# A change to a kernel

A Trainium2 kernel in raw Bass. Each change is traced through the code before it is run; then its result is given, and at the end why.

## The inputs

From the reference program:

~~~python
kernel_name = 'mk_adj_preln_d2_adj_256_02dfce'
_drawn_inputs = setup_inputs
def setup_inputs(seed: int = 0):
    np.random.seed(seed)
    _w = jnp.asarray
    def _rec_inputs():
        import jax
        import jax.numpy as jnp
        _gk = jax.random.key(seed)
        x = -0.000929 + 1 * jax.random.normal(jax.random.fold_in(_gk, 1), (8192, 256), jnp.float32)
        _a = jax.random.bernoulli(jax.random.fold_in(_gk, 2), 0.000488281, (8192, 8192))
        _a = jnp.logical_or(_a, jnp.swapaxes(_a, -1, -2))
        _a = jnp.logical_or(_a, jnp.eye(8192, dtype=bool))
        adj = _a.astype(jnp.int32)
        return x, adj
    x, adj = _rec_inputs()
    def _L0_gnn_setup():
        import jax, jax.numpy as jnp
        import numpy as np
        NEG_INF = -1000000000.0
        LEAKY_SLOPE = 0.2
        key = jax.random.key(seed)
        k1, k2, k3, k4 = jax.random.split(key, 4)
        N, F_IN, F_OUT = (4096, 256, 256)
        h = jax.random.normal(k1, (N, F_IN), dtype=jnp.float32)
        adj = jax.random.randint(k2, (N, N), 0, 2, dtype=jnp.int32)
        W = jax.random.normal(k3, (F_IN, F_OUT), dtype=jnp.float32) / np.sqrt(F_IN)
        a = jax.random.normal(k4, (2 * F_OUT,), dtype=jnp.float32) / np.sqrt(2 * F_OUT)
        return {'h': h, 'adj': adj, 'W': W, 'a': a}
    _L0_gnn_all = _L0_gnn_setup()
    _L0_gnn_in = {k: v for k, v in _L0_gnn_all.items() if k in ('W', 'a', )}
    del _L0_gnn_all
    def _L1_gnn_setup():
        import jax, jax.numpy as jnp
        import numpy as np
        N, D = (8192, 256)
        NEG_BIG = -9000000000000000.0
        key = jax.random.key(seed)
        k1, k2, k3 = jax.random.split(key, 3)
        h = jax.random.normal(k1, (N, D), dtype=jnp.float32)
        adj = jax.random.randint(k2, (N, N), 0, 2, dtype=jnp.int32)
        bound = np.sqrt(6.0 / (2 * D + 1)).astype(np.float32)
        a = jax.random.uniform(k3, (2 * D, 1), dtype=jnp.float32, minval=-bound, maxval=bound)
        return {'h': h, 'adj': adj, 'a': a}
    _L1_gnn_all = _L1_gnn_setup()
    _L1_gnn_in = {k: v for k, v in _L1_gnn_all.items() if k in ('a', )}
    del _L1_gnn_all
    return {
        "x": x,
        "adj": adj,
        "L0_gnn_W": _L0_gnn_in["W"],
        "L0_gnn_a": _L0_gnn_in["a"],
        "L1_gnn_a": _L1_gnn_in["a"],
    }
def setup_inputs(seed=0):
    import zlib
    import numpy as np
    out = dict(_drawn_inputs(seed))
    spreads = {}
    factors = {}
    for name, (base, spread) in spreads.items():
        noise = np.random.default_rng([zlib.crc32(name.encode()), seed]).standard_normal(out[name].shape)
        drawn = base * np.exp(spread * noise) if base else spread * noise
        out[name] = jnp.asarray(drawn.astype(out[name].dtype))
    for name, factor in factors.items():
        out[name] = (out[name] * factor).astype(out[name].dtype)
    return out
~~~

## The kernel

This version passes the check below. Parts that the changes do not touch are left out, as marked.

~~~python
import concourse.bass as bass
from concourse import mybir
from contextlib import ExitStack
import math
EDGE = 0.000488281
MOST = 24
ND = 18
def slot_counts(n, tiles, rows):
    p = 2 * EDGE - EDGE * EDGE
    chance = [math.exp(math.lgamma(n) - math.lgamma(k + 1) - math.lgamma(n - k) + k * math.log(p)
                       + (n - 1 - k) * math.log(1 - p)) for k in range(MOST)]
    counts = []
    for m in range(tiles):
        c = 1
        while c < MOST - 1:
            above = max(0.0, 1.0 - math.fsum(chance[:c + 1]))
            r = tiles * rows
            if r * above + 4 * math.sqrt(r * above * (1 - above)) + 1 <= rows * m:
                break
            c += 1
        counts.append(c)
    return counts
def word_place(t, blocks):
    k, q = divmod(t // 2, blocks)
    return q, (k & 1) * 4 + (k & 2) + k // 4, t % 2
def two_layer_graph_attention(nc, x, adj, w0, a0, a1, key_pos, ident, tri, caps, row_ids, self_pos, out):
    f32, f16 = mybir.dt.float32, mybir.dt.float16
    u16, i32 = mybir.dt.uint16, mybir.dt.int32
    f8, f8e5 = mybir.dt.float8e4, mybir.dt.float8e5
    bf16 = mybir.dt.bfloat16
    ALU = mybir.AluOpType
    ACT = mybir.ActivationFunctionType
    AX = mybir.AxisListType
    RMAX = bass.bass_isa.ReduceOp.max
    P = 128
    N, D = x.shape
    T = N // P
    EPS = 1e-5
    SLOPE0 = 0.2
    SLOPE1 = 0.01
    VS = 2048.0
    BITS = 16
    WPB = P // BITS
    HALF = BITS // 2
    PAIR = 0x0101
    ROW = D + 2
    DV = D + 1
    Q = 4
    QC = N // Q
    QB = QC // P
    XC = 8
    EDGES = [0, 2, XC // 2] + list(range(XC, N // P + 1, XC))
    NCH = len(EDGES) - 1
    TAKE = 24
    XB = 4
    LAG = 5
    XL = 1
    UN = 4
    VU = 16
    NPK = 4
    PKL = 3
    NX = 4
    SP0 = ND
    NS = T - SP0
    assert NS % 2 == 0 and UN == NX == NPK
    KW = 16
    NK = N // KW
    HK = NK // 2
    HT = 16
    KT = 2 * HT
    SLOTS = MOST
    DEG, OWN, H1S, H2S, RSTD, NMR, SELF = range(SLOTS, SLOTS + 7)
    REC = SLOTS + 7
    KC = 20
    KC0 = 2
    NOTHING = -1e30
    SORT = NS + 2
    GROUPS = 8
    GW = N // GROUPS // 4
    BQ = N // BITS // P
    ROUNDS = 3
    pk_d = nc.dram_tensor("packed_adj", (T, P, T * WPB), u16).ap()
    x1_d = nc.dram_tensor("x_after_layer0", (T, P, D), f32).ap()
    h_d = nc.dram_tensor("h_of_layer1", (N + 1, ROW), f32).ap()
    h_by = h_d[1:N + 1, :].rearrange("(q p b) c -> q b p c", q=BQ, p=P, b=BITS)
    def place(t):
        return word_place(t, BQ)
    def h_rows(t):
        q, i, h = place(t)
        return h_by[q, i + HALF * h, :, :]
    rec_d = nc.dram_tensor("sorted_records", (NS * P, REC + D), f32).ap()
    h1_d = nc.dram_tensor("h1_row", (T, P), f32).ap()
    x_v = x.rearrange("(m p h) d -> p m h d", p=P, h=2)
    adj_v = adj.rearrange("(m p h) n -> m h p n", p=P, h=2)
    out_v = out.rearrange("(m p h) d -> p m h d", p=P, h=2)
    outer = ExitStack()
    with outer:
        banks = outer.enter_context(nc.psum_tensor("banks", [P, 8, 512], f32))
        bank = [banks[:, i, :] for i in range(8)]
        h1all = outer.enter_context(nc.sbuf_tensor("h1all", [P, T], f32))
        h2all = outer.enter_context(nc.sbuf_tensor("h2all", [P, T], f32))
        rec = outer.enter_context(nc.sbuf_tensor("rec", [P, NS, REC], i32))
        rec_f = rec[:, :, :].bitcast(f32)
        capv = outer.enter_context(nc.sbuf_tensor("capv", [P, NS], f32))
        cnt = outer.enter_context(nc.sbuf_tensor("cnt", [P, NS], f32))
        full = outer.enter_context(nc.sbuf_tensor("full", [P, 4], f32))
        idf = outer.enter_context(nc.sbuf_tensor("idf", [P, P], f32))
        ctx = ExitStack()
        with ctx:
            def sb(name, shape, dt):
                return ctx.enter_context(nc.sbuf_tensor(name, shape, dt))
            def sem(name):
                return ctx.enter_context(nc.semaphore(name))
            SH = 4
            HV = sb("HV", [P, T + SH, ROW], f32)
            H = HV[:, SH:T + SH, :]
            V0 = HV[:, 0:T, :].bitcast(f16).rearrange("p t (s c) -> p t s c", s=2)
            adj_i = sb("adj_i", [P, Q, QC], i32)
            adj_f = sb("adj_f", [P, 2, N], f8)
            adjT = sb("adjT", [P, 2, HALF, BQ * P], u16)
            adjT_h = adjT[:, :, :, :].bitcast(f8).rearrange("p b i (q r h) -> p b i q r h", q=BQ, h=2)
            pk = sb("pk", [P, NPK, BQ * P], u16)
            idb = sb("idb", [P, P], bf16)
            w_sb = sb("w_sb", [P, 2, DV], f32)
            first = sb("first", [P, D], f32)
            arow = first[:, 0:D]
            a1row = sb("a1row", [P, 2, D], f32)
            HVf = HV[:, :, :].rearrange("p t c -> p (t c)")
            scores = HV[:, SH - 1:SH - 1 + T, DV]
            st = sb("st", [P, XC, 6], f32)
            mv = sb("mv", [P, T, 2], f32)
            std = sb("std", [P, T], f32)
            rstd = sb("rstd", [P, T], f32)
            nmr = sb("nmr", [P, T], f32)
            rmax = sb("rmax", [P, 1], f32)
            Mb = sb("Mb", [P, 1], f32)
            nM = sb("nM", [P, 1], f32)
            p0 = sb("p0", [P, T], f32)
            p0s = sb("p0s", [P, T], f32)
            junk = sb("junk", [P, D], f32)
            eps = sb("eps", [P, 1], f32)
            xt = sb("xt", [P, NX, D], f32)
            x1 = sb("x1", [P, NX, D], f32)
            hh = sb("hh", [P, NX, ROW], f32)
            rden = sb("rden", [P, 2], f32)
            hT = sb("hT", [P, 2, 2, P], f32)
            ysb = sb("ysb", [P, D], f32)
            lr = sb("lr", [P, D], f32)
            st1 = sb("st1", [P, 6], f32)
            keypos = sb("keypos", [P, NK], f32)
            fold4 = sb("fold4", [P, 2, 4 * GW], i32)
            fold2 = sb("fold2", [P, 2 * GW], i32)
            fold1 = sb("fold1", [P, 2, 2, GW], i32)
            tail = HV[:, T:T + SH, :].rearrange("p a b -> p (a b)")
            kraw = tail[:, 0:NK]
            khi = tail[:, NK:NK + UN * KT].rearrange("p (u s) -> p u s", u=UN)
            ki = tail[:, NK + UN * KT:NK + 2 * UN * KT].rearrange("p (u s) -> p u s", u=UN).bitcast(i32)
            ktop = sb("ktop", [P, UN, KT], f32)
# ... lines 159 to 163 left out
            kbase = ktop
            kc = sb("kc", [P, UN, ROUNDS, KT], f32)
            fl = sb("fl", [P, 4], f32)
            cnt8 = sb("cnt8", [P, UN], f32)
            trib = sb("trib", [P, 2 * P], f16)
            own = sb("own", [P, NS], i32)
            selfpos = sb("selfpos", [P, NS], f32)
            selff = sb("selff", [P, NS], f32)
            low = tail.bitcast(f16)
            over = low[:, 0:(KC + 1) * NS].rearrange("p (k m) -> p k m", k=KC + 1)
            scanb = low[:, (KC + 1) * NS:(2 * KC + 1) * NS].rearrange("p (k m) -> p k m", k=KC)
            scana = w_sb[:, :, :].rearrange("p c n -> p (c n)").bitcast(f16)[:, 0:KC * NS]\
                .rearrange("p (k m) -> p k m", k=KC)
            member = hT[:, :, :, :].rearrange("p b c n -> p (b c n)").bitcast(f16)[:, 0:KC * NS]\
                .rearrange("p (k m) -> p k m", k=KC)
            prod = tail[:, 0:KC * NS].rearrange("p (k m) -> p k m", k=KC)
            xr = sb("xr", [P, SH, REC + D], f32)
            sums2 = sb("sums2", [P, 2, KC], f16)
            pbs = sb("pbs", [P, KC], f32)
            rsum = sb("rsum", [P, NS], f32)
            rank = sb("rank", [P, NS], i32)
            fence = sb("fence", [P, 2], f32)
            mv1 = sb("mv1", [P, 2], f32)
            h12 = sb("h12", [P, 2], f32)
            std1 = sb("std1", [P, 1], f32)
            rstd1 = sb("rstd1", [P, T], f32)
            nmr1 = sb("nmr1", [P, T], f32)
            h1T = fold4[0:T, 0, 0:P].bitcast(f32)
            turned = [banks[:, i, 0:BQ * P // 2] for i in range(2)]
            acc = [bank[2], bank[3]]
            tps = [bank[4], bank[5]]
            wps = [bank[3], bank[6], bank[7]]
            kps = [bank[6], bank[7]]
            const_in = sem("const_in")
            w_in = sem("w_in")
            warm = sem("warm")
            x_in = [sem(f"x_in{i}") for i in range(XB)]
            adj_in = [sem(f"adj_in{i}") for i in range(Q)]
            xt_in = [sem(f"xt_in{i}") for i in range(NX)]
            ones_set = sem("ones_set")
            ucol_ready = sem("ucol_ready")
            st_ready = sem("st_ready")
            mv_ready = sem("mv_ready")
            std_ready = sem("std_ready")
            rstd_ready = sem("rstd_ready")
            nmr_ready = sem("nmr_ready")
            h_ready = sem("h_ready")
            hT_ready = sem("hT_ready")
            proj_ready = sem("proj_ready")
            wh_ready = sem("wh_ready")
            rmax_ready = sem("rmax_ready")
            M_ready = sem("M_ready")
            nM_ready = sem("nM_ready")
            p0_ready = sem("p0_ready")
            p0s_ready = sem("p0s_ready")
            vhi_ready = sem("vhi_ready")
            v0_ready = sem("v0_ready")
            conv_done = sem("conv_done")
            quarters_seen = sem("quarters_seen")
            masks_due = sem("masks_due")
            idb_ready = sem("idb_ready")
            words_ps = sem("words_ps")
            pk_ready = sem("pk_ready")
            pk_out = [sem(f"pk_out{i}") for i in range(NPK)]
            adjT_ready = sem("adjT_ready")
            acc_ready = sem("acc_ready")
            rden_ready = sem("rden_ready")
            tr_ready = sem("tr_ready")
            ysb_ready = sem("ysb_ready")
            lr_ready = sem("lr_ready")
            x1_ready = sem("x1_ready")
            st1_ready = sem("st1_ready")
            mv1_ready = sem("mv1_ready")
            std1_ready = sem("std1_ready")
            rstd1_ready = sem("rstd1_ready")
            nmr1_ready = sem("nmr1_ready")
            hh_ready = sem("hh_ready")
            h12_ready = sem("h12_ready")
            h12_kept = sem("h12_kept")
            adj_read = sem("adj_read")
            fold_ready = sem("fold_ready")
            keys_ready = sem("keys_ready")
            top_ready = sem("top_ready")
            dec_ready = sem("dec_ready")
            c24_ready = sem("c24_ready")
            dummy_set = sem("dummy_set")
            dummy_out = sem("dummy_out")
            hh_ones = sem("hh_ones")
            sort_ready = sem("sort_ready")
            totals_ready = sem("totals_ready")
            rank_ps = sem("rank_ps")
            rank_ready = sem("rank_ready")
            rec_copied = sem("rec_copied")
            rec_in = sem("rec_in")
            h1T_ps = sem("h1T_ps")
            h1T_sb = sem("h1T_sb")
            h1_out = sem("h1_out")
            x1_out = [sem(f"x1_out{i}") for i in range(NX)]
            xs_in = [sem(f"xs_in{i}") for i in range(SH)]
            xs_out = [sem(f"xs_out{i}") for i in range(SH)]
            hh_out = [sem(f"hh_out{i}") for i in range(NX)]
            block = ctx.enter_context(nc.Block())
            SPARSE, DENSE = SP0, -NS
            CONVERTS = list(range(T - 2 * Q * 4 - 4, T - 4, 4))
            FOLDS = {CONVERTS[Q - 1] + 3: 0, CONVERTS[2 * Q - 1] + 3: 1}
            def offset(t):
                return SPARSE if t < NS else DENSE
            @block.sync
            def _(sp):
                def load_chunk(c):
                    if c >= XB:
                        sp.wait_ge(x_in[c % XB], c // XB * 32)
                    for h in range(2):
                        sp.dma_start(H[:, EDGES[c] + h:EDGES[c + 1]:2, 0:D],
                                     x_v[:, EDGES[c] // 2:EDGES[c + 1] // 2, h, :]).then_inc(x_in[c % XB], 16)
                load_chunk(0)
                sp.dma_start(w_sb[:, :, 1:DV], w0.rearrange("(c p) n -> p c n", p=P)).then_inc(w_in, 16)
                sp.dma_start(arow, a0[D:2 * D].rearrange("(o n) -> o n", o=1)
                             .partition_broadcast(P)).then_inc(w_in, 16)
                sp.dma_start(idf[:, :], ident).then_inc(w_in, 16)
                for c in range(1, NCH):
                    load_chunk(c)
                sp.dma_start(a1row[:, :, :], a1.rearrange("(o s n) b -> o s (n b)", o=1, s=2)
                             .partition_broadcast(P)).then_inc(const_in, 16)
                sp.dma_start(keypos[:, :], key_pos.rearrange("(o n) -> o n", o=1).partition_broadcast(P))\
                    .then_inc(const_in, 16)
                sp.dma_start(trib[:, :], tri).then_inc(const_in, 16)
                sp.dma_start(capv[:, :], caps.rearrange("(o n) -> o n", o=1).partition_broadcast(P))\
                    .then_inc(const_in, 16)
                sp.dma_start(own[:, :], row_ids).then_inc(const_in, 16)
                sp.dma_start(selfpos[:, :], self_pos).then_inc(const_in, 16)
                sp.wait_ge(dummy_set, 2)
                sp.dma_start(h_d[0:1, :], hh[0:1, 0, :]).then_inc(dummy_out, 16)
                sp.wait_ge(hh_ones, 1)
                def load(t, off, quarters, first):
                    for q in quarters:
                        if not first:
                            sp.wait_ge(conv_done, t * Q - Q + q + 1)
                        sp.dma_start(adj_i[:, q, :], adj_v[(t + off) // 2, (t + off) % 2, :, q * QC:(q + 1) * QC])\
                            .then_inc(adj_in[q], 16)
                def load_x(t, off, b, first):
                    if not first:
                        sp.wait_ge(x1_ready, t - NX + 1)
                    sp.dma_start(xt[:, b, :], x_v[:, (t + off) // 2, (t + off) % 2, :]).then_inc(xt_in[b], 16)
                def store_words(t, off, pb):
                    sp.wait_ge(pk_ready, t + 1)
                    sp.dma_start(pk_d[t + off, :, :], pk[:, pb, :]).then_inc(pk_out[pb], 16)
                def store_x1(t, off, b):
                    sp.wait_ge(x1_ready, t + 1)
                    sp.dma_start(x1_d[bass.ds(t + off, 1), :, :].rearrange("o p n -> p (o n)"),
                                 x1[:, b, :]).then_inc(x1_out[b], 16)
                def store_h(t, off, b):
                    sp.wait_ge(h12_kept, 3 * t + 3)
                    sp.dma_start(h_rows(t + off), hh[:, b, :]).then_inc(hh_out[b], 16)
                def whole(t):
                    if t < T:
                        load(t, offset(t), range(0, 1), t == 0)
                    if PKL <= t < T + PKL:
                        store_words(t - PKL, offset(t - PKL), (t - PKL) % NPK)
                    if t < T:
                        load(t, offset(t), range(1, 2), t == 0)
                    if LAG <= t:
                        store_x1(t - LAG, offset(t - LAG), (t - LAG) % NX)
                    if XL <= t < T + XL:
                        load_x(t - XL, offset(t - XL), (t - XL) % NX, t - XL < NX)
                    if LAG + 1 <= t:
                        store_h(t - LAG - 1, offset(t - LAG - 1), (t - LAG - 1) % NX)
                    if t < T:
                        load(t, offset(t), range(2, Q), t == 0)
                for t in range(T + XL):
                    whole(t)
                for i in range(SH):
                    sp.wait_ge(xs_out[i], 16 * len(range(i, NS, SH)))
                sp.dma_start(rec_f[:, :, :], rec_d[:, 0:REC].rearrange("(m p) c -> p m c", p=P)).then_inc(rec_in, 16)
                for t in range(T + XL, T + LAG):
                    whole(t)
                sp.wait_ge(h1T_sb, 1)
                sp.dma_start(h1_d, h1T).then_inc(h1_out, 16)
                store_h(T - 1, DENSE, NX - 1)
                sp.wait_ge(rec_in, 16)
                sp.wait_ge(h1_out, 16)
                for b in range(NPK):
                    sp.wait_ge(pk_out[b], 16 * (T // NPK))
                for b in range(NX):
                    sp.wait_ge(x1_out[b], 16 * (T // NX))
                    sp.wait_ge(hh_out[b], 16 * (T // NX))
            @block.gpsimd
            def _(pool):
                nc.gpsimd.memset(eps[:, :], EPS).then_inc(ones_set, 1)
                nc.gpsimd.memset(hh[0:1, 0, 0:DV], 0.0).then_inc(dummy_set, 1)
                nc.gpsimd.memset(hh[0:1, 0, DV:ROW], NOTHING).then_inc(dummy_set, 1)
                nc.gpsimd.memset(HV[:, SH:T + SH, D:ROW], 1.0).then_inc(ones_set, 1)
                pool.wait_ge(dummy_out, 16)
                nc.gpsimd.memset(hh[:, :, D:DV], 1.0).then_inc(hh_ones, 1)
                pool.wait_ge(rmax_ready, 1)
                nc.gpsimd.partition_all_reduce(Mb[:, :], rmax[:, :], P, RMAX).then_inc(M_ready, 1)
                pool.wait_ge(rank_ready, 1)
                def copy_record(m):
                    nc.gpsimd.tensor_copy(xr[:, m % SH, 0:REC], rec_f[:, m, :]).then_inc(rec_copied, 1)
                def order(m):
                    pool.wait_ge(xs_in[m % SH], 16 * (m // SH + 1))
                    pool.wait_ge(rec_copied, m + 1)
                    pool.indirect_dma_start(rec_d, bass.IndirectOffsetOnAxis(ap=rank[:, m:m + 1], axis=0),
                                            xr[:, m % SH, :], None).then_inc(xs_out[m % SH], 16)
                for m in range(NS):
                    if m >= SH:
                        pool.wait_ge(xs_out[m % SH], 16 * (m // SH))
                    pool.wait_ge(x1_out[m % NX], 16 * (m // NX + 1))
                    pool.dma_start(xr[:, m % SH, REC:REC + D], x1_d[SP0 + m, :, :]).then_inc(xs_in[m % SH], 16)
                    copy_record(m)
                    if m >= 2:
                        order(m - 2)
                order(NS - 2)
                order(NS - 1)
                for i in range(SH):
                    pool.wait_ge(xs_out[i], 16 * len(range(i, NS, SH)))
            @block.scalar
            def _(act):
                def convert(t, b, qs, first):
                    for q in qs:
                        act.wait_ge(adj_in[q], (t + 1) * 16)
                        if not first and q == qs[0]:
                            act.wait_ge(adj_read, t - 1)
                        act.sem_inc(quarters_seen, 1)
                        nc.scalar.activation(adj_f[:, b, q * QC:(q + 1) * QC], adj_i[:, q, :],
                                             ACT.Copy, scale=2.0, saturate=False).then_inc(conv_done, 1)
                def roots(c):
                    act.wait_ge(mv_ready, EDGES[c + 1])
                    nc.scalar.activation(std[:, EDGES[c]:EDGES[c + 1]], mv[:, EDGES[c]:EDGES[c + 1], 1],
                                         ACT.Sqrt, bias=eps[:, :]).then_inc(std_ready, 1)
                def copy_hT(t):
                    act.wait_ge(tr_ready, t + 1)
                    if t >= 2:
                        act.wait_ge(proj_ready, t - 1)
                    nc.scalar.activation(hT[:, t % 2, :, :].rearrange("p c n -> p (c n)"),
                                         tps[t % 2][:, 0:D], ACT.Copy).then_inc(hT_ready, 1)
                def relus(c):
                    act.wait_ge(nmr_ready, c + 1)
                    for t in range(EDGES[c], EDGES[c + 1]):
                        nc.scalar.activation(H[:, t, 0:D], H[:, t, 0:D], ACT.Relu,
                                             scale=rstd[:, t:t + 1],
                                             bias=nmr[:, t:t + 1]).then_inc(h_ready, 1)
                        if t >= 2:
                            copy_hT(t - 2)
                        if t in CONVERTS:
                            k = CONVERTS.index(t)
                            convert(k // Q, k // Q, [k % Q], True)
                act.wait_ge(ones_set, 1)
                nc.scalar.activation(std1[:, :], eps[:, :], ACT.Sqrt, bias=eps[:, :]).then_inc(warm, 1)
                roots(0)
                relus(0)
                roots(1)
                for c in range(2, NCH):
                    roots(c)
                    if c == NCH - 1:
                        act.wait_ge(warm, 1)
                        nc.scalar.activation(std1[:, :], eps[:, :], ACT.Exp).then_inc(warm, 1)
                    relus(c - 1)
                relus(NCH - 1)
                copy_hT(T - 2)
                copy_hT(T - 1)
                def copy_words(t, b, pb, reuse):
                    act.wait_ge(words_ps, t + 1)
                    if reuse is not None:
                        act.wait_ge(pk_out[pb], reuse)
                    nc.scalar.activation(pk[:, pb, :], turned[b].bitcast(u16), ACT.Copy).then_inc(pk_ready, 1)
                for t in range(2):
                    copy_words(t, t, t, None)
                act.wait_ge(wh_ready, T)
                act.wait_ge(nM_ready, 1)
                nc.scalar.activation(p0[:, :], scores, ACT.Exp, bias=nM[:, :]).then_inc(p0_ready, 1)
                act.wait_ge(p0s_ready, 1)
                def weigh(t, first):
                    if not first:
                        act.wait_ge(v0_ready, t - SH + 1)
                    nc.scalar.activation(V0[:, t, 0, 0:DV], H[:, t, 0:DV], ACT.Copy,
                                         scale=p0s[:, bass.ds(t, 1)]).then_inc(vhi_ready, 1)
                for t in range(SH):
                    weigh(t, True)
                for t in range(SH, VU):
                    weigh(t, False)
                with act.Fori(1, T // VU) as k:
                    for j in range(VU):
                        weigh(k * VU + j, False)
                def roots1(t):
                    act.wait_ge(mv1_ready, t + 1)
                    nc.scalar.activation(std1[:, :], mv1[:, 1:2], ACT.Sqrt, bias=eps[:, :])\
                        .then_inc(std1_ready, 1)
                def finish(t, b):
                    act.wait_ge(nmr1_ready, t + 1)
                    nc.scalar.activation(hh[:, b, 0:D], x1[:, b, :], ACT.Relu,
                                         scale=rstd1[:, bass.ds(t, 1)],
                                         bias=nmr1[:, bass.ds(t, 1)]).then_inc(hh_ready, 1)
                def copy_sums(t, b):
                    act.wait_ge(rden_ready, t + 1)
                    if t is not 0:
                        act.wait_ge(lr_ready, t)
                    nc.scalar.activation(ysb[:, :], acc[b][:, 0:D], ACT.Copy, scale=rden[:, b:b + 1])\
                        .then_inc(ysb_ready, 1)
                def step(t, j, reuse, pk_reuse, converts=True, words=True):
                    if converts:
                        convert(t + 3, (j + 1) % 2, range(0, 1), False)
                    if words:
                        copy_words(t + 1, (j + 1) % 2, (j + 1) % NPK, pk_reuse)
                    copy_sums(t - 1, (j - 1) % 2)
                    if converts:
                        convert(t + 3, (j + 1) % 2, range(1, Q // 2), False)
                    roots1(t - 1)
                    if converts:
                        convert(t + 3, (j + 1) % 2, range(Q // 2, Q - 1), False)
                    if reuse is not None:
                        act.wait_ge(hh_out[(j - 1) % NX], reuse)
                    finish(t - 1, (j - 1) % NX)
                    if converts:
                        convert(t + 3, (j + 1) % 2, range(Q - 1, Q), False)
                convert(2, 0, range(0, Q), False)
                convert(3, 1, range(0, Q // 2), False)
                copy_words(2, 0, 2, None)
                convert(3, 1, range(Q // 2, Q), False)
                act.wait_ge(hh_ones, 1)
                for t in range(1, 2 * NX):
                    step(t, t % NX, 16 if t > NX else None, 16 * ((t + 1) // NPK) or None, words=t > 1)
                with act.Fori(2, T // NX - 1) as k:
                    for j in range(NX):
                        step(k * NX + j, j, k * 16 - 16 if j == 0 else k * 16, k * 16 + 16 * ((j + 1) // NPK))
                last = T // NX - 1
                for j in range(NX):
                    t = last * NX + j
                    step(t, j, 16 * (last - 1) if j == 0 else 16 * last, 16 * ((t + 1) // NPK),
                         t + 3 < T, t + 1 < T)
                copy_sums(T - 1, 1)
                roots1(T - 1)
                act.wait_ge(hh_out[NX - 1], 16 * last)
                finish(T - 1, NX - 1)
            @block.vector
            def _(dve):
                def score_columns():
                    dve.wait_ge(w_in, 16 * 3)
                    nc.vector.tensor_copy(idb[:, :], idf[:, :]).then_inc(idb_ready, 1)
                    for c in range(2):
                        nc.vector.tensor_tensor_reduce(out=junk[:, :], in0=w_sb[:, c, 1:DV], in1=arow,
                                                       scale=1.0, scalar=0.0, op0=ALU.mult, op1=ALU.add,
                                                       accum_out=w_sb[:, c, 0:1]).then_inc(ucol_ready, 1)
                        dve.wait_ge(ucol_ready, c + 1)
                def take_wh(t):
                    dve.wait_ge(proj_ready, t + 1)
                    at = (SH + t) * ROW
                    nc.vector.tensor_copy(HVf[:, at - 1:at + D], wps[t % 3][:, 0:DV]).then_inc(wh_ready, 1)
                def statistics(c):
                    dve.wait_ge(x_in[c % XB], 32 * (c // XB + 1))
                    if c:
                        dve.wait_ge(mv_ready, EDGES[c])
                    for t in range(EDGES[c], EDGES[c + 1]):
                        nc.vector.bn_stats(st[:, t % XC, :], H[:, t, 0:D]).then_inc(st_ready, 1)
                        if t >= TAKE:
                            take_wh(t - TAKE)
                    for t in range(EDGES[c], EDGES[c + 1]):
                        dve.wait_ge(st_ready, t + 1)
                        nc.vector.bn_aggr(mv[:, t, :], st[:, t % XC, :]).then_inc(mv_ready, 1)
                def scales(c):
                    cs = slice(EDGES[c], EDGES[c + 1])
                    dve.wait_ge(std_ready, c + 1)
                    nc.vector.reciprocal(rstd[:, cs], std[:, cs]).then_inc(rstd_ready, 1)
                    dve.wait_ge(mv_ready, EDGES[c + 1])
                    dve.wait_ge(rstd_ready, c + 1)
                    nc.vector.scalar_tensor_tensor(nmr[:, cs], mv[:, cs, 0], -1.0, rstd[:, cs],
                                                   ALU.mult, ALU.mult).then_inc(nmr_ready, 1)
                statistics(0)
                scales(0)
                score_columns()
                statistics(1)
                scales(1)
                dve.wait_ge(ones_set, 2)
                for c in range(2, NCH):
                    statistics(c)
                    if c > 2:
                        scales(c - 1)
                def fold(t, b, part):
                    whole = adj_f[:, b, :].bitcast(i32)
                    four, one = fold4[:, b, :], fold1[:, b, :, :]
                    if part == 0:
                        dve.wait_ge(conv_done, t * Q + Q)
                        nc.vector.scalar_tensor_tensor(four, whole[:, 0:4 * GW], 1, whole[:, 4 * GW:8 * GW],
                                                       ALU.logical_shift_right, ALU.bitwise_or)\
                            .then_inc(adj_read, 1)
                    elif part == 1:
                        dve.wait_ge(adj_read, t + 1)
                        nc.vector.scalar_tensor_tensor(fold2[:, :], four[:, 0:2 * GW], 2, four[:, 2 * GW:4 * GW],
                                                       ALU.logical_shift_right, ALU.bitwise_or)\
                            .then_inc(fold_ready, 1)
                    elif part == 2:
                        dve.wait_ge(fold_ready, t * 3 + 1)
                        nc.vector.tensor_scalar(one[:, 0, :], fold2[:, 0:GW], 3, None, ALU.logical_shift_right)\
                            .then_inc(fold_ready, 1)
                    else:
                        dve.wait_ge(fold_ready, t * 3 + 2)
                        nc.vector.scalar_tensor_tensor(one[:, 1, :], fold2[:, GW:2 * GW], 1, one[:, 0, :],
                                                       ALU.logical_shift_left, ALU.bitwise_or)\
                            .then_inc(fold_ready, 1)
                def make_keys(t, b):
                    dve.wait_ge(fold_ready, t * 3 + 3)
                    nc.vector.tensor_tensor(kraw, fold1[:, b, 1, :].bitcast(u16), keypos[:, :], ALU.add)\
                        .then_inc(keys_ready, 1)
                def unpack(t, b, pb):
                    dve.wait_ge(pk_ready, t + 1)
                    for i in range(HALF):
                        if i <= 6:
                            last = nc.vector.tensor_scalar(adjT[:, b, i, :], pk[:, pb, :], PAIR << i, 6 - i,
                                                           ALU.bitwise_and, ALU.logical_shift_left)
                        else:
                            last = nc.vector.tensor_scalar(adjT[:, b, i, :], pk[:, pb, :], PAIR << i, i - 6,
                                                           ALU.bitwise_and, ALU.logical_shift_right)
                    last.then_inc(adjT_ready, 1)
                for t in range(T - TAKE, T - TAKE + XC - 2):
                    take_wh(t)
                    if t in FOLDS:
                        for part in range(4):
                            fold(FOLDS[t], FOLDS[t], part)
                scales(NCH - 1)
                for t in range(T - TAKE + XC - 2, T):
                    take_wh(t)
                    if t in FOLDS:
                        for part in range(4):
                            fold(FOLDS[t], FOLDS[t], part)
                dve.wait_ge(wh_ready, T)
                nc.vector.reduce_max(rmax[:, :], scores, AX.X).then_inc(rmax_ready, 1)
                nc.vector.memset(full[:, :], 0.0)
                nc.vector.memset(fl[:, :], 0.0)
                unpack(0, 0, 0)
                unpack(1, 1, 1)
                dve.wait_ge(M_ready, 1)
                nc.vector.tensor_scalar(nM[:, :], Mb[:, :], -1.0, None, ALU.mult).then_inc(nM_ready, 1)
                dve.wait_ge(p0_ready, 1)
                nc.vector.tensor_scalar(p0s[:, :], p0[:, :], VS, None, ALU.mult).then_inc(p0s_ready, 1)
                with dve.Fori(0, T // VU) as k:
                    for j in range(VU):
                        t = k * VU + j
                        dve.wait_ge(vhi_ready, t + 1)
                        nc.vector.scalar_tensor_tensor(V0[:, t, 1, 0:DV], H[:, t, 0:DV],
                                                       p0s[:, bass.ds(t, 1)], V0[:, t, 0, 0:DV],
                                                       ALU.mult, ALU.subtract).then_inc(v0_ready, 1)
                def normalise(t, b):
                    dve.wait_ge(acc_ready, t + 1)
                    nc.vector.reciprocal(rden[:, b:b + 1], acc[b][:, D:DV]).then_inc(rden_ready, 1)
                def keep_dots(t, off, b):
                    nc.vector.tensor_copy(h1all[:, bass.ds(t + off, 1)], h12[:, 0:1]).then_inc(h12_kept, 1)
                    nc.vector.tensor_copy(h2all[:, bass.ds(t + off, 1)], h12[:, 1:2]).then_inc(h12_kept, 1)
                    nc.vector.tensor_copy(hh[:, b, DV:ROW], h12[:, 1:2]).then_inc(h12_kept, 1)
                def add_x(t, b, n_in, reuse, kept, off):
                    dve.wait_ge(ysb_ready, t + 1)
                    nc.vector.scalar_tensor_tensor(lr[:, :], ysb[:, :], SLOPE0, ysb[:, :], ALU.mult,
                                                   ALU.max).then_inc(lr_ready, 1)
                    dve.wait_ge(lr_ready, t + 1)
                    dve.wait_ge(xt_in[b], n_in)
                    if reuse is not None:
                        dve.wait_ge(x1_out[b], reuse)
                    nc.vector.tensor_tensor(x1[:, b, :], lr[:, :], xt[:, b, :], ALU.add)\
                        .then_inc(x1_ready, 1)
                    dve.wait_ge(x1_ready, t + 1)
                    nc.vector.bn_stats(st1[:, :], x1[:, b, :]).then_inc(st1_ready, 1)
                    dve.wait_ge(st1_ready, t + 1)
                    if kept is not None:
                        keep_dots(t - 1, off, (b - 1) % NX)
                    nc.vector.bn_aggr(mv1[:, :], st1[:, :]).then_inc(mv1_ready, 1)
                def scale_h(t):
                    dve.wait_ge(std1_ready, t + 1)
                    nc.vector.reciprocal(rstd1[:, t:t + 1], std1[:, :]).then_inc(rstd1_ready, 1)
                    dve.wait_ge(mv1_ready, t + 1)
                    dve.wait_ge(rstd1_ready, t + 1)
                    nc.vector.scalar_tensor_tensor(nmr1[:, t:t + 1], mv1[:, 0:1], -1.0, rstd1[:, t:t + 1],
                                                   ALU.mult, ALU.mult).then_inc(nmr1_ready, 1)
                def dots(t, b, kept):
                    dve.wait_ge(hh_ready, t + 1)
                    if kept is not None:
                        dve.wait_ge(h12_kept, kept)
                    for s in range(2):
                        nc.vector.tensor_tensor_reduce(out=junk[:, :], in0=hh[:, b, 0:D],
                                                       in1=a1row[:, s, :], scale=1.0, scalar=0.0,
                                                       op0=ALU.mult, op1=ALU.add,
                                                       accum_out=h12[:, s:s + 1])\
                            .then_inc(h12_ready, 1)
                        dve.wait_ge(h12_ready, 2 * t + s + 1)
# ... lines 646 to 665 left out
                BITS_OPS = 13 + 5 * ROUNDS
                PER = BITS_OPS + 1
                def lists(e):
                    return min(UN, NS - e * UN)
                def decode_bits(e):
                    n = [0]
                    def done(instruction):
                        n[0] += 1
                        instruction.then_inc(dec_ready, 1)
                        dve.wait_ge(dec_ready, e * PER + n[0])
# ... lines 676 to 719 left out
                def decode_end(e):
                    u = lists(e)
                    dve.wait_ge(c24_ready, (e * UN + u) * 5)
                    nc.vector.tensor_copy(rec[:, e * UN:e * UN + u, 0:SLOTS], c24[:, 0:u, :])
                    nc.vector.tensor_copy(cnt[:, e * UN:e * UN + u], cnt8[:, 0:u])
                    nc.vector.tensor_tensor(full[:, :], full[:, :], fl[:, :], ALU.max)\
                        .then_inc(dec_ready, 1)
                    dve.wait_ge(dec_ready, e * PER + PER)
                def decode(e, j):
                    if j == 0:
                        decode_bits(e)
                    decode_list(e, j)
                    if j == lists(e) - 1:
                        decode_end(e)
# ... lines 734 to 754 left out
                def counts(t):
                    return (16 * ((t - 1) // NX + 1), 16 * ((t - 1) // NX) or None, 3 * (t - 1) or None,
                            offset(t - 2))
                SCAN = [1 << i for i in range((NS - 1).bit_length())]
# ... lines 759 to 774 left out
                def sort_scan():
                    src = member
                    for i, d in enumerate(SCAN):
                        dst = (scanb, scana)[i % 2]
                        nc.vector.tensor_copy(dst[:, :, 0:d], src[:, :, 0:d]).then_inc(sort_ready, 1)
                        nc.vector.tensor_tensor(dst[:, :, d:NS], src[:, :, d:NS], src[:, :, 0:NS - d], ALU.add)\
                            .then_inc(sort_ready, 1)
                        dve.wait_ge(sort_ready, KC + 4 + 2 * (i + 1))
                        src = dst
# ... lines 784 to 833 left out
                def transpose_h(t):
                    pe.wait_ge(h_ready, t + 1)
                    if t >= 2:
                        pe.wait_ge(hT_ready, t - 1)
                    for c in range(2):
                        last = nc.tensor.transpose(tps[t % 2][:, c * P:(c + 1) * P],
                                                   H[:, t, c * P:(c + 1) * P], idf[:, :])
                    last.then_inc(tr_ready, 1)
# ... lines 842 to 907 left out
        G = 3
        NGD = SP0 // G
        AGAIN = T - -(-(T - SP0) // (2 * G)) * (2 * G)
        SHIFT = AGAIN - NGD * G
        NG = NGD + (T - AGAIN) // G
        assert AGAIN >= 0 and NGD % 2 == 0 and SHIFT % 2 == 0
        GC = G * P
        CB = 4
        NC = T // CB
        C = NGD * NC
        HS = 8
        UB = 2
        NU = NC // UB
        HB = CB // 2
        AN = 4
        RB = 2 * AN
        BIG = 2.0 ** 100
        BS = 6
        NBUF = 4
        LEAD = 3
        FIRST = 1.25
        HEAD = 0.25
        OUT_LAG = 5
        NOUT = 6
        NACC = 3
# ... lines 933 to 946 left out
        def lead_of(q):
            return sum(1 for b in begin if b < q + LEAD) if q < len(row) else len(batch)
        def ended(q):
            if q == len(row):
                return NS
            return sum(1 for m in range(NS - 1) if q > at[m + 1] + min(3, slots[m + 1] - 1))
        ctx = ExitStack()
        with ctx:
            def sb(name, shape, dt):
                return ctx.enter_context(nc.sbuf_tensor(name, shape, dt))
            def sem(name):
                return ctx.enter_context(nc.semaphore(name))
# ... lines 959 to 1046 left out
                def load_words(g, half, shift=0):
                    at = half * (T // 2 * WPB)
                    sp.dma_start(pkg[:, half, :, :],
                                 pk_d[bass.ds(g * G + shift, G), :, at:at + T // 2 * WPB]
                                 .rearrange("g p n -> p g n")).then_inc(pkg_in[half], 16)
                def load_h1(g, b, shift=0):
                    sp.dma_start(h1bc[:, b, :], h1_d[bass.ds(g * G + shift, G), :]
                                 .rearrange("g p -> (g p)").rearrange("(o n) -> o n", o=1)
                                 .partition_broadcast(P)).then_inc(h1bc_in[b], 16)
# ... lines 1056 to 1063 left out
                def load_rows(m):
                    if m >= NOUT:
                        sp.wait_ge(so_out[m % NOUT], m // NOUT * 16)
                    sp.dma_start(sout[:, m % NOUT, :], rec_d[m * P:(m + 1) * P, REC:REC + D]).then_inc(x1s_in[m % NOUT], 16)
                def load_x1(g, shift=0):
                    sp.dma_start(x1g[:, :, :], x1_d[bass.ds(g * G + shift, G), :, :]
                                 .rearrange("g p n -> p g n")).then_inc(x1g_in, 16)
                def store_out(k, b, shift=0):
                    sp.wait_ge(o_ready, k * (2 * G) + (b * G + G))
                    for i in range(G):
                        sp.dma_start(out_v[:, bass.ds(k * G + (b + shift // 2 + (b + i) // 2), 1), (b + i) % 2, :]
                                     .rearrange("p o d -> p (o d)"), x1g[:, i, :]).then_inc(o_out, 16)
                def stored(k, b):
                    sp.wait_ge(o_out, k * (32 * G) + 16 * G * (b + 1))
                def next_words(g, half, shift=0):
                    sp.wait_ge(bits_ready, g * NU + (half + 1) * (NU // 2))
                    load_words(g + 1, half, shift)
                def next_h1(g, b, shift=0):
                    sp.wait_ge(sign_ready, (g * NC + NC) * 2)
                    load_h1(g + 2, b, shift)
# ... lines 1084 to 1146 left out
                def scatter(m):
                    pool.wait_ge(so_ready, m + 1)
                    pool.indirect_dma_start(
                        out, bass.IndirectOffsetOnAxis(ap=rec[:, m, OWN:OWN + 1], axis=0),
                        sout[:, m % NOUT, :], None).then_inc(so_out[m % NOUT], 16)
# ... lines 1152 to 1175 left out
                def high_halves(t, j, n_in):
                    act.wait_ge(h_in[j // 2], n_in)
                    for s, V in ((0, Vp), (1, Vn)):
                        nc.scalar.activation(V[:, t, 0, :], hs[:, j, :], ACT.Copy,
                                             scale=Es[:, s, tiles[t]:tiles[t] + 1]).then_inc(vhi1_ready, 1)
                def signs(u, n, g2, c, h, reuse):
                    if reuse:
                        act.wait_ge(unit_used, u - RB + 1)
                        act.sem_inc(halves_seen, 1)
                    for jb in range(h * HB, (h + 1) * HB):
                        j = c * CB + jb
                        i = nc.scalar.activation(adjn_b[:, c % AN, jb // 2, :, jb % 2], h1bc[:, g2, :], ACT.Relu,
                                                 scale=-BIG, bias=nh2[:, tiles[j]:tiles[j] + 1], saturate=False)
                    i.then_inc(sign_ready, 1)
                def scale_sums(g, first):
                    act.wait_ge(fac_ready, g * 2 + 2)
                    if not first:
                        act.wait_ge(o_ready, g * G)
                    for i in range(G):
                        nc.scalar.activation(evn[:, i, :], bank[2 * i + 1][:, 0:D], ACT.Copy,
                                             scale=fac[:, 1, i:i + 1]).then_inc(evn_ready, 1)
                def weights(k):
                    m, s0, s1 = batch[k]
                    act.wait_ge(gat_in[k % NBUF], 16 * fills[k])
                    if k >= 2:
                        act.wait_ge(w8_ready, k - 1)
                    for i, scale in ((0, 1.0), (1, SLOPE1)):
                        nc.scalar.activation(e8[:, k % 2, i, 0:s1 - s0], gat[:, k % NBUF, 0:s1 - s0, DV],
                                             ACT.Exp, scale=scale, bias=hb[:, i, m:m + 1]).then_inc(e8_ready, 1)
                def self_row(m):
                    if m >= NACC:
                        act.wait_ge(so_ready, m - NACC + 1)
                    act.wait_ge(x1s_in[m % NOUT], 16 * (m // NOUT + 1))
                    nc.scalar.activation(sacc[:, m % NACC, 0, 0:D], sout[:, m % NOUT, :], ACT.Relu,
                                         scale=wself[:, 1, m:m + 1], bias=wself[:, 2, m:m + 1])\
                        .then_inc(self_added, 1)
                    nc.scalar.activation(sacc[:, m % NACC, 0, D:DV], wself[:, 0, m:m + 1], ACT.Copy)\
                        .then_inc(self_added, 1)
                def weigh(k0, k1):
                    for k in range(k0, k1):
                        if batch[k][1] == 0:
                            self_row(batch[k][0])
                        weights(k)
                def halves(c):
                    for j in range(CB):
                        t = c * CB + j
                        high_halves(t, t % HS, t // HS * 32 + 32)
                def signs_of(n):
                    if n % NC == 0:
                        act.wait_ge(h1bc_in[n // NC % 2], 16 * (n // NC // 2 + 1))
                    for h in range(2):
                        signs(2 * n + h, n, n // NC % 2, n % NC, h, 2 * n + h >= RB)
# ... lines 1228 to 1253 left out
                    def dense(g, g2, n_in, tail):
                        act.wait_ge(h1bc_in[g2], n_in)
                        for c in range(NC):
                            for h in range(2):
                                signs((g * NC + c) * 2 + h, g * NC + c, g2, c, h, True)
                            if c == 0 and tail:
                                scale_sums(g - 1, False)
# ... lines 1261 to 1317 left out
                def low_halves(t, j):
                    for s, V in ((0, Vp), (1, Vn)):
                        dve.wait_ge(vhi1_ready, 2 * t + s + 1)
                        nc.vector.scalar_tensor_tensor(V[:, t, 1, :], hs[:, j, :],
                                                       Es[:, s, tiles[t]:tiles[t] + 1], V[:, t, 0, :],
                                                       ALU.mult, ALU.subtract).then_inc(v_ready, 1)
# ... lines 1324 to 1340 left out
                def masks(c):
                    at = c % UB * (CB // 2)
                    return (adjp[:, c // UB % 2, at:at + CB // 2, :].rearrange("p i r -> p (i r)").bitcast(i32),
                            adjn[:, c % AN, :, :].rearrange("p i r -> p (i r)").bitcast(i32))
                def negatives(n, g, c):
                    both, part = masks(c)
                    if c % UB == 0:
                        dve.wait_ge(bits_ready, g * NU + c // UB + 1)
                    dve.wait_ge(sign_ready, n * 2 + 2)
                    nc.vector.scalar_tensor_tensor(part, both, 0, part, ALU.logical_shift_right, ALU.bitwise_and)\
                        .then_inc(neg_ready, 1)
                def positives(n, c):
                    both, part = masks(c)
                    dve.wait_ge(neg_ready, n + 1)
                    nc.vector.scalar_tensor_tensor(both, both, 0, part, ALU.logical_shift_right, ALU.bitwise_xor)\
                        .then_inc(pos_ready, 1)
# ... lines 1357 to 1376 left out
                def add_negatives(g):
                    for i in range(G):
                        dve.wait_ge(evn_ready, g * G + i + 1)
                        dve.wait_ge(pos_taken, g * G + i + 1)
                        nc.vector.scalar_tensor_tensor(x1g[:, i, :], x1g[:, i, :], 1.0, evn[:, i, :],
                                                       ALU.mult, ALU.add)\
                            .then_inc(o_ready, 1)
                def larger(k):
                    b = batch[k][2] - batch[k][1]
                    dve.wait_ge(e8_ready, 2 * k + 2)
                    if k >= 2:
                        dve.wait_ge(row_added, begin[k - 1])
                    nc.vector.tensor_tensor(w8[:, k % 2, 0:b], e8[:, k % 2, 0, 0:b], e8[:, k % 2, 1, 0:b],
                                            ALU.max).then_inc(w8_ready, 1)
# ... lines 1391 to 1409 left out
                def join(m):
                    dve.wait_ge(row_added, at[m + 1])
                    sums = sacc[:, m % NACC, 0, :]
                    nc.vector.scalar_tensor_tensor(sums, sums, 1.0, sacc[:, m % NACC, 1, :], ALU.mult, ALU.add)\
                        .then_inc(sacc_ready, 1)
                def divide(m):
                    dve.wait_ge(sacc_ready, m + 1)
                    nc.vector.reciprocal(srd[:, m % 2:m % 2 + 1], sacc[:, m % NACC, 0, D:DV])\
                        .then_inc(srd_ready, 1)
                def add_x1(m):
                    dve.wait_ge(srd_ready, m + 1)
                    dve.wait_ge(x1s_in[m % NOUT], 16 * (m // NOUT + 1))
                    nc.vector.scalar_tensor_tensor(sout[:, m % NOUT, :], sacc[:, m % NACC, 0, 0:D],
                                                   srd[:, m % 2:m % 2 + 1], sout[:, m % NOUT, :],
                                                   ALU.mult, ALU.add).then_inc(so_ready, 1)
# ... lines 1425 to 1533 left out
_INS = ['x', 'adj', 'L0_gnn_W', 'L0_gnn_a', 'L1_gnn_a']
def kernel(**inputs):
# ... lines 1536 to 1541 left out
    def add(name, a):
        arrays[name] = a
        args.append(nc.dram_tensor(name, a.shape, _mybir.dt.from_np(a.dtype), kind="ExternalInput").ap())
# ... lines 1545 to 1556 left out
    out = nc.dram_tensor("out", inputs["x"].shape, _mybir.dt.float32, kind="ExternalOutput").ap()
# ... lines 1558 to 1561 left out
~~~

## The check

Each version is built for the chip and then run in the instruction-level simulator with its race detector on. The run must end, and the outputs must be finite and agree with the reference within bounds. A version can fail by a data race, a semaphore race, a deadlock, NaN or inf, wrong values, a read of memory that it has not written, or a refusal by the build. The simulator fills memory that was never written with NaN and refuses most reads of bytes that still belong to an earlier tile.

## Change 1, to the kernel above

~~~diff
--- before.py
+++ after.py
@@ -51,7 +51,8 @@
     XC = 8
     EDGES = [0, 2, XC // 2] + list(range(XC, N // P + 1, XC))
     NCH = len(EDGES) - 1
-    TAKE = 24
+    DIRECT = 3
+    TAKE = 18
     XB = 4
     LAG = 5
     XL = 1
@@ -265,7 +266,7 @@
             block = ctx.enter_context(nc.Block())
             SPARSE, DENSE = SP0, -NS
             CONVERTS = list(range(T - 2 * Q * 4 - 4, T - 4, 4))
-            FOLDS = {CONVERTS[Q - 1] + 3: 0, CONVERTS[2 * Q - 1] + 3: 1}
+            FOLDS = {T - TAKE: 0, CONVERTS[2 * Q - 1] + 3: 1}
             def offset(t):
                 return SPARSE if t < NS else DENSE
             @block.sync
@@ -410,15 +411,16 @@
                             convert(k // Q, k // Q, [k % Q], True)
                 act.wait_ge(ones_set, 1)
                 nc.scalar.activation(std1[:, :], eps[:, :], ACT.Sqrt, bias=eps[:, :]).then_inc(warm, 1)
-                roots(0)
-                relus(0)
-                roots(1)
-                for c in range(2, NCH):
+                for c in range(DIRECT):
+                    roots(c)
+                    relus(c)
+                for c in range(DIRECT, NCH):
                     roots(c)
                     if c == NCH - 1:
                         act.wait_ge(warm, 1)
                         nc.scalar.activation(std1[:, :], eps[:, :], ACT.Exp).then_inc(warm, 1)
-                    relus(c - 1)
+                    if c > DIRECT:
+                        relus(c - 1)
                 relus(NCH - 1)
                 copy_hT(T - 2)
                 copy_hT(T - 1)
@@ -531,12 +533,13 @@
                 statistics(0)
                 scales(0)
                 score_columns()
-                statistics(1)
-                scales(1)
+                for c in range(1, DIRECT):
+                    statistics(c)
+                    scales(c)
                 dve.wait_ge(ones_set, 2)
-                for c in range(2, NCH):
+                for c in range(DIRECT, NCH):
                     statistics(c)
-                    if c > 2:
+                    if c > DIRECT:
                         scales(c - 1)
                 def fold(t, b, part):
                     whole = adj_f[:, b, :].bitcast(i32)
~~~

### Trace

Step 1. The hunks in order.
- Constants: `DIRECT = 3` is new and `TAKE` goes from 24 to 18. TAKE governs when `take_wh` drains `wps` (banks 3, 6, 7) into `HVf`, counting `wh_ready`.
- `FOLDS`: key of fold 0 becomes `T - TAKE`; touches `adj_f`, `fold4`, `fold2`, `fold1`, `adj_read`, `fold_ready`.
- Scalar queue: chunks 0 to 2 run `roots(c)`, `relus(c)` together; the lagged loop begins at 3. Touches `std`, `H`, `hT`, `std_ready`, `h_ready`, `hT_ready`.
- Vector queue: chunks 0 to 2 run `statistics(c)`, `scales(c)` together; the wait `ones_set >= 2` moves behind chunk 2; the lagged loop begins at 3.

Step 2. Sizes. N = 8192, T = 64, EDGES = 0, 2, 4, 8, 16, 24, ..., 64, so NCH = 10. Chunk 2 is tiles 4..7, chunk 3 is 8..15, and from 3 on chunk c is tiles 8(c-2)..8(c-1)-1. No tensor changes size, so space is untouched.

Step 3. Are the two queues still complete and paired? Scalar: roots 0, relus 0, roots 1, relus 1, roots 2, relus 2, roots 3, then (roots 4, relus 3), ..., (roots 9, Exp, relus 8), relus 9. Vector: stats/scales 0, 1, 2, then stats 3, (stats 4, scales 3), ..., (stats 9, scales 8), and `scales(NCH - 1)` between the tail loops. Each chunk appears once, in ascending order on both, so `std_ready >= c + 1`, `nmr_ready >= c + 1` and `mv_ready >= EDGES[c + 1]` name the right instructions. The condition `c > DIRECT` skips relus 2 and scales 2 in the loop because both have already run.

Step 4. First trips. Scalar `roots(1)` needs mv_ready 4 from stats 1; Vector reaches stats 1 after scales 0 (std_ready 1, given before relus 0) and `score_columns`, which needs only `w_in` and its own counts. Relus 0 copies no hT since `t >= 2` fails. Relus 1 does copy_hT(0) and copy_hT(1), needing `tr_ready` 1 and 2; `transpose_h(0)` and `(1)` need only `h_ready` 1 and 2, which relus 0 gave. Scales 2 waits std_ready 3: roots 2 follows relus 1, with copy_hT(0) and (1) carrying no `proj_ready` wait. So Vector passes chunk 2 without any take.

Step 5. Can relus 2 block on a take that Vector cannot reach? Tile 4 does copy_hT(2), needing proj_ready 1; tile 7 does copy_hT(5), needing proj_ready 4, that is project(3). With three `wps` banks, project(3) must follow take_wh(0), though the body of `project` is left out. Take_wh(0) comes in stats 4 at t = 18. Before it Vector runs stats 3 with no scales, then stats 4 at t = 16, 17: no Scalar result is demanded. So Scalar may stall at tile 7 and is freed there.

Step 6. The smaller TAKE: does stats c demand a projection whose scales stand behind it? Stats c takes tiles 8(c-2)-18 = 8c-34 through 8c-27. Scales issued by then reach chunk c-2, tiles up to 8c-25. For c = 4: takes 0..5, relus done through tile 7, and `copy_hT(t - 2)` at tile 7 copies hT(5). Take 5 is therefore reachable. For c = 7: takes 22..29, relu through 31, hT through 29. For c = 9: takes 38..45, relu through 47, hT through 45. Each time the last take uses exactly the last copied hT: no tile to spare, but no cycle in the printed lines. `transpose_h(8c-27)` waits `h_ready` 8c-26 and `hT_ready` 8c-28, both in hand.

Step 7. This margin holds if the TensorE order issues project(t) no later than after transpose(t+2). The TensorE loop is left out, so that order cannot be seen. `copy_hT(t)` waiting for project(t-2) bounds the lag without fixing it. The printed lag of the Scalar queue is two, which agrees with the margin.

Step 8. Does Scalar reach relus c-2 while Vector sits in stats c? It stands behind roots(c-1), needing mv_ready EDGES[c], satisfied by stats c-1. Tile 8c-25 does copy_hT(8c-27), needing project(8c-29), which needs take_wh(8c-32), inside the same stats c. For c = 4 that index is 0; for c = 9 it is 40. Takes and copies advance alternately. After stats c, scales(c-1) needs std_ready c from roots(c-1), which precedes relus(c-2). No circle.

Step 9. The tail. Stats 9 ends with take 45 and `range(T - TAKE, T - TAKE + XC - 2)` is 46..51, so takes are continuous. Scales 8 has run; relus 8 goes to tile 55, giving hT 53, beyond 51. Its copy_hT(53) needs project(51), which needs take 48, in this loop. Roots 9 precedes relus 8, so scales 9 gets std_ready 10. The second loop takes 52..63, with hT 62 and 63 from the two final copies.

Step 10. FOLDS. CONVERTS = 28, 32, ..., 56. The old key 43 would lie outside the tail loops now starting at 46; the new key 46 is inside the first loop, and 59 is inside the second, so both folds run. Fold 0 waits conv_done 4: those converts sit at relus tiles 28, 32, 36, 40. Take 46 already required copy_hT(46) behind relu 48, so they have been issued. Fold 1 waits conv_done 8, last at tile 56, while take 59 needs relu 61. `convert(2, 0)` still waits adj_read 1 before overwriting `adj_f[:, 0]`, and the later parts of a fold wait on `adj_read` (part 1) and `fold_ready` (parts 2 and 3).

Step 11. Earlier takes: do they overwrite live data? Take t writes the last column of row t-1 and columns 0..D-1 of tile t. `dve.wait_ge(proj_ready, t + 1)` puts it behind the transposes, relu and bn_stats of tile t. The GpSimd memset of columns D:ROW ends before `ones_set` 2, and no take precedes stats 4, past the moved wait. Bn_stats, relu and transpose of chunks 0..2 touch only 0:D, so they do not meet the memset.

Step 12. Same-engine hazards on Vector: the Trainium skill's Vector engine page says a dependent read on one engine needs a semaphore. In the new order `scales(2)` waits `rstd_ready` and `mv_ready` before its product, and stats 3 waits mv_ready 8 before reusing `st` slots. Both are covered.

Step 13. Weighing. No fault appears in the printed lines. The riskiest place is take 8c-27 inside stats c, with zero slack, closed by `copy_hT(t - 2)` at tile 8c-25, whose scales already ran. The remaining doubt is the unseen TensorE interleaving, where a longer projection lag would make a deadlock. The forecast is a pass.

Verdict before the run: it passes the check (chance of passing: 86 in 100).

### Result

The version passed the check. It also gave the right result on a Trainium2 chip.

## Why change 1 passed

A near version deadlocked:

~~~text
DeadlockException: Deadlock detected!
simulate(): machine quiescent with 20 timeline(s) still parked — deadlock:
  core 0 I-1136: parked on SemWait { wait: SyncWait { sync_type: semaphore, id: 126, ant_name: Some("rmax_ready"), wait_mode: sem_ge_imm, wait_value: Some(1), wait_reg: None }, receive_overhead_ns: 35 }
  core 0 I-1592: parked on SemWait { wait: SyncWait { sync_type: semaphore, id: 118, ant_name: Some("mv_ready"), wait_mode: sem_ge_imm, wait_value: Some(24), wait_reg: None }, receive_overhead_ns: 8 }
[cut]
~~~

From that version to this one:

~~~diff
--- before.py
+++ after.py
@@ -53,5 +53,5 @@
     NCH = len(EDGES) - 1
     DIRECT = 3
-    TAKE = 16
+    TAKE = 18
     XB = 4
     LAG = 5
~~~

The place that could most easily have broken is a take inside `statistics(c)` that asks for a projection whose relus stand behind that same chunk's statistics. `TAKE = 18` keeps it right. `statistics(4)` covers tiles 16 to 23 and takes 0 to 5. `relus(2)` ends at tile 7, where `copy_hT(t - 2)` supplies hT 5, exactly the last one needed.

With `TAKE = 16`, the same chunk takes 0 to 7. At tile 22 `take_wh(6)` waits `proj_ready` 7. Projection 6 needs hT 6, copied at tile 8 in `relus(3)`. That stands behind `roots(4)`, which waits `mv_ready` for `EDGES[5]` = 24. The aggregates that would reach 24 follow the whole bn_stats loop, so `mv_ready` stays at 16.

The message shows a wait for `mv_ready` 24. It names no queue, but I-1592 is likely `roots(4)`, since Vector's own waits for 24 lie behind `statistics(4)`. The `rmax_ready` wait is likely GpSimd's, a bystander.

The rule comes from the code: each queue runs in order, so a take may need no relu queued behind a root that waits for that take's own chunk. By the count, 17 would also fail, on take 6 at tile 23 (not run).

The trace in hindsight. The forecast was right. Step 6 decided it, with "no tile to spare, but no cycle in the printed lines"; the near version confirms the thin margin, since two tiles less deadlocks. Step 8 followed the Scalar side of the same cycle. Recounted, one detail is false: step 8 puts `roots(c-1)` before `relus(c-2)` for every c, but at c = 4 `relus(2)` is in the direct loop and `roots(3)` follows it. No circle comes of it, since `relus(2)` is freed by take 0 and `roots(3)` then needs only `mv_ready` 16. The other steps hold. Steps 5 to 8 rest on the TensorE loop and `project`, which are left out; step 7 says that TensorE's order is unseen. The simulator pass settles that the order suffices there, and the separate chip run gave the right result.

To carry over. When a consumer's lag is shortened in a software pipeline across in-order queues, find the last item each chunk consumes and check that its producer is not queued behind a wait on that same chunk; do this at the first chunk that consumes and at the tail.
